# A change to a kernel

A Trainium2 kernel in raw Bass. Each change is traced through the code before it is run; then its result is given, and at the end why.

## The inputs

From the reference program:

~~~python
kernel_name = 'mk_conv_preact_d4_conv_nchw96_45f794'
~~~

The reference program's inputs, by name, type and shape:

~~~text
x: float32 [2, 96, 48, 48]
L0_conv_in_proj_w: float32 [384, 96]
L0_conv_conv_w: float32 [192, 1, 3, 3]
L0_conv_conv_b: float32 [192]
L0_conv_x_proj_w: float32 [4, 38, 192]
L0_conv_dt_proj_w: float32 [4, 192, 6]
L0_conv_dt_proj_b: float32 [4, 192]
L0_conv_A_log: float32 [4, 192, 16]
L0_conv_Ds: float32 [4, 192]
L0_conv_ln_g: float32 [192]
L0_conv_ln_b: float32 [192]
L0_conv_c1_w: float32 [384, 192, 1, 1]
L0_conv_c1_b: float32 [384]
L0_conv_bn1_g: float32 [384]
L0_conv_bn1_b: float32 [384]
L0_conv_bn1_m: float32 [384]
L0_conv_bn1_v: float32 [384]
L0_conv_c2_w: float32 [384, 1, 3, 3]
L0_conv_c2_b: float32 [384]
L0_conv_bn2_g: float32 [384]
L0_conv_bn2_b: float32 [384]
L0_conv_bn2_m: float32 [384]
L0_conv_bn2_v: float32 [384]
L0_conv_c3_w: float32 [96, 384, 1, 1]
L0_conv_c3_b: float32 [96]
L0_conv_se1_w: float32 [48, 96]
L0_conv_se1_b: float32 [48]
L0_conv_se2_w: float32 [96, 48]
L0_conv_se2_b: float32 [96]
L1_conv_weight: float32 [96, 96, 96]
L1_conv_bias: float32 [96]
L1_conv_mask: float32 [96, 96, 96]
L2_conv_diff_metric: float32 [96, 2, 2]
L3_conv_conv0_w: float32 [32, 32, 3, 3]
L3_conv_conv0_b: float32 [32]
L3_conv_conv05_w: float32 [64, 64, 1, 1]
L3_conv_conv05_b: float32 [64]
L3_conv_conv1_w: float32 [64, 64, 1, 1]
L3_conv_conv1_b: float32 [64]
L3_conv_conv2_w: float32 [96, 96, 3, 3]
L3_conv_conv2_b: float32 [96]
L3_conv_alpha_w1: float32 [8, 32]
L3_conv_alpha_b1: float32 [8]
L3_conv_alpha_w2: float32 [1, 8]
L3_conv_alpha_b2: float32 [1]
L3_conv_gfreq_w1: float32 [8, 32]
L3_conv_gfreq_b1: float32 [8]
L3_conv_gfreq_w2: float32 [128, 8]
L3_conv_gfreq_b2: float32 [128]
L3_conv_gsp_w1: float32 [8, 32]
L3_conv_gsp_b1: float32 [8]
L3_conv_gsp_w2: float32 [64, 8]
L3_conv_gsp_b2: float32 [64]
L3_conv_gfft_w1: float32 [8, 32]
L3_conv_gfft_b1: float32 [8]
L3_conv_gfft_w2: float32 [128, 8]
L3_conv_gfft_b2: float32 [128]
~~~

## The kernel

This version passes the check below. Parts that the changes do not touch are left out, as marked.

~~~python
from contextlib import ExitStack
import math
import numpy as np
import concourse.bass as bass
from concourse import mybir
F32 = mybir.dt.float32
BF16 = mybir.dt.bfloat16
I32 = mybir.dt.int32
ALU = mybir.AluOpType
ACT = mybir.ActivationFunctionType
AX = mybir.AxisListType
B, C, H, W = 2, 96, 48, 48
L = H * W
# ... lines 14 to 17 left out
CH = 8 * W
NC = L // CH
BANK = 512
SEG = 2 * CH
NSEG = L // SEG
PW = W + 2
# ... lines 24 to 28 left out
C3 = C // 3
HID = 8
UH = W // 2 + 1
class Steps:
    def __init__(self, eng, sem):
        self.eng, self.sem, self.n = eng, sem, 0
# ... lines 35 to 40 left out
    def sb(name, shape, dt=F32):
        return ctx.enter_context(nc.sbuf_tensor(f"{tag}_{name}", shape, dt))
    def sem(name):
        s = ctx.enter_context(nc.semaphore(f"{tag}_{name}"))
        numbers.append(s.num)
        return s
# ... lines 47 to 57 left out
def by_image(ap):
    return ap.rearrange("p (h w) -> p h w", w=W)
# ... lines 60 to 70 left out
def group_norm(nc, tag, X, ps, gavg, st, outs, eps=1e-5):
    with ExitStack() as ctx:
        sb, sem = space(nc, ctx, tag)
        bn = sb("bn", [C, B, NC, 6])
        d, sq, var, t1, t2 = (sb(n, [C, B]) for n in ("d", "sq", "var", "t1", "t2"))
        s_dve, s_stat, s_mean, s_spread, s_var, s_inv, s_root = map(
            sem, ("dve", "stat", "mean", "spread", "var", "inv", "root"))
# ... lines 78 to 115 left out
def load(nc, tag, pairs):
    with ExitStack() as ctx:
        _, sem = space(nc, ctx, tag)
        s_in = sem("in")
        block = ctx.enter_context(nc.Block())
        @block.sync
        def _(sp):
            for dst, src in pairs:
                sp.dma_start(dst, src).then_inc(s_in, 16)
            sp.wait_ge(s_in, 16 * len(pairs))
def l0_project(nc, a, XG, ps, XI, Z, ahead):
    with ExitStack() as ctx:
        sb, sem = space(nc, ctx, "l0p")
# ... lines 129 to 134 left out
        s_in, s_pad, s_mm, s_ev, s_silu, s_tap, s_first, s_prod, s_sum = map(
            sem, "in pad mm ev silu tap first prod sum".split())
# ... lines 137 to 220 left out
def l0_steps(nc, a, ps, XI, Z, d, w_bc, w_dt, w_up, al):
    with ExitStack() as ctx:
        sb, sem = space(nc, ctx, "l0s")
# ... lines 224 to 228 left out
        P = sb("P", [128, L])
# ... lines 230 to 235 left out
        s_in, s_na, s_dt, s_pa, s_pd, s_bc, s_bce, s_hi, s_mid, s_lo, s_rest, s_xt = map(
            sem, "in na dt pa pd bc bce hi mid lo rest xt".split())
        s_x, s_ab, s_e, s_ln, s_wm, s_q, s_a, s_dl, s_vv = map(sem, "x ab e ln wm q a dl vv".split())
        s_out, s_pin, s_pair, s_pout = map(sem, "out pin pair pout".split())
# ... lines 240 to 488 left out
def l0_scan(nc, a, ps, ident, d):
    with ExitStack() as ctx:
        sb, sem = space(nc, ctx, "l0c")
# ... lines 492 to 503 left out
        s_in = [sem(f"in{i}") for i in range(2)]
# ... lines 505 to 510 left out
        PB, PC, PY = 0, SEG, 3 * BANK
# ... lines 512 to 569 left out
        def _(pe):
            def spread(rows, at, j, done):
                i, n = (j // N) % 2, j % N
                t = j // (N * NSEG * K)
                for lo, hi in pieces(at):
                    mm = pe.matmul(ps[:, lo:hi], sel[:, t % 2, n * 128:(n + 1) * 128], rows[:, i, lo - at:hi - at],
                                   start=True, stop=True)
                mm.then_inc(done, 1)
# ... lines 578 to 723 left out
def l0_norm(nc, a, ps, Z, Y, d, ahead):
    with ExitStack() as ctx:
        sb, sem = space(nc, ctx, "l0n")
# ... lines 727 to 735 left out
        s_in, s_dve, s_mean, s_yc, s_sq, s_var, s_eps, s_inv, s_root, s_rep, s_n, s_aff, s_add = map(
# ... lines 737 to 803 left out
        def _(dve):
# ... lines 805 to 807 left out
            for j, (t, k) in enumerate(adds):
# ... lines 809 to 815 left out
                if k == 1:
                    ins = dve.scalar_tensor_tensor(dst, src, dsum[:, t:t + 1], dst, ALU.add, ALU.add)
                else:
                    ins = dve.tensor_tensor(dst, src, dst, ALU.add)
                ins.then_inc(s_add, 1)
            for q in range(T * NC):
# ... lines 822 to 824 left out
                cs = slice(c * CH, (c + 1) * CH)
                dve.tensor_tensor(iv[:, t, cs], Y[:, t, cs], ps[:, o:o + CH], ALU.subtract).then_inc(s_yc, 1)
            for c in range(NC):
                cs = slice(c * CH, (c + 1) * CH)
                dve.wait_ge(s_var, c + 1)
                dve.tensor_scalar(var[:, cs], ps[0:B, c * BANK:c * BANK + CH], 1e-5, None, ALU.add).then_inc(s_eps, 1)
            for c in range(NC):
                cs = slice(c * CH, (c + 1) * CH)
                dve.wait_ge(s_eps, c + 1)
                dve.reciprocal(root[:, cs], var[:, cs]).then_inc(s_inv, 1)
            def normalise(c):
                for t in range(T):
                    q = c * T + t
                    dve.wait_ge(s_rep, q + 1)
                    cs = slice(c * CH, (c + 1) * CH)
                    dve.tensor_tensor(yk[:, t, cs], ps[:, (q % 8) * BANK:(q % 8) * BANK + CH], iv[:, t, cs], ALU.mult
                                      ).then_inc(s_n, 1)
            for c in range(NC + 1):
                if c < NC:
                    normalise(c)
                if c:
                    cs = slice((c - 1) * CH, c * CH)
# ... lines 847 to 849 left out
def l0_ffn(nc, ps, X, U, acc, w):
# ... lines 851 to 855 left out
    with ExitStack() as ctx:
        sb, sem = space(nc, ctx, "l0f")
# ... lines 858 to 864 left out
        to = sb("to", [C, B, L])
        m, s1, s2 = sb("m", [C, B, NC]), sb("s1", [C // 2, B]), sb("s2", [C, B])
        mean = sb("mean", [C, B])
        (s_dve, s_inv, s_root, s_bn, s_pad, s_c1, s_ev, s_tap, s_t3, s_c3, s_o, s_m, s_h, s_s1, s_g, s_e
         ) = map(sem, "dve inv root bn pad c1 ev tap t3 c3 o m h s1 g e".split())
        s_first, s_prod, s_sum = map(sem, "first prod sum".split())
# ... lines 871 to 914 left out
        def _(act):
            act.wait_ge(s_inv, 1)
            act.activation(sc[:, :, :], t1[:, :, :], ACT.Sqrt).then_inc(s_root, 1)
            act.wait_ge(s_bn, 1)
            act.wait_ge(s_pad, 3)
            def stage(j):
# ... lines 921 to 923 left out
                for c in range(NC):
                    act.wait_ge(s_c1, NC * j + c + 1)
                    act.activation(pad[:, j % 3, 1 + 8 * c:9 + 8 * c, 1:1 + W],
                                   ps[:, c * BANK:c * BANK + CH].rearrange("p (h w) -> p h w", w=W), ACT.Relu,
                                   scale=sc[:, 0, ot:ot + 1], bias=bi[:, 0, ot:ot + 1]).then_inc(s_ev, 1)
# ... lines 929 to 937 left out
            def finish(j):
# ... lines 939 to 942 left out
                act.activation(t3[:, ot, :], acc[:, j % 3, :], ACT.Relu, scale=sc[:, 1, ot:ot + 1],
                               bias=bi[:, 1, ot:ot + 1]).then_inc(s_t3, 1)
            def out(b):
                for c in range(NC):
# ... lines 947 to 949 left out
                    act.activation(to[:, b, c * CH:(c + 1) * CH], ps[0:C, o:o + CH], ACT.Identity,
                                   bias=c3b[:, :], accum_out=m[:, b, c:c + 1]).then_inc(s_o, 1)
# ... lines 952 to 961 left out
            act.activation(s1[:, :], ps[0:C // 2, 6 * BANK:6 * BANK + B], ACT.Relu, bias=seb[0:C // 2, 0:1]).then_inc(s_s1, 1)
            act.wait_ge(s_g, 1)
            act.activation(s2[:, :], ps[0:C, 7 * BANK:7 * BANK + B], ACT.Sigmoid, bias=seb[:, 1:2]).then_inc(s_e, 1)
        @block.vector
        def _(dve):
            step = Steps(dve, s_dve)
            for i in range(3):
                dve.memset(pad[:, i, :, :], 0.0).then_inc(s_pad, 1)
# ... lines 970 to 972 left out
            dve.wait_ge(s_root, 1)
# ... lines 974 to 994 left out
            dve.tensor_scalar(mean[:, :], mean[:, :], 1.0 / L, None, ALU.mult).then_inc(s_m, 1)
# ... lines 996 to 1011 left out
def l1_pairs(nc, a, ps, X, pad, d):
    with ExitStack() as ctx:
        sb, sem = space(nc, ctx, "l1")
        wa = sb("wa", [128, PT, C])
        bias = sb("bias", [C, 1])
        rows, p = sb("rows", [C, B, PW, W]), sb("p", [C, B, L])
# ... lines 1018 to 1021 left out
        s_w, s_edge, s_sum, s_sump, s_p, s_prod, s_used, s_out = map(
            sem, "w edge sum sump p prod used out".split())
# ... lines 1024 to 1036 left out
        def _(sp):
            sp.dma_start(wa[:, :, :], d["pairs"]).then_inc(s_w, 16)
            sp.dma_start(bias[:, :], a["l1b"]).then_inc(s_w, 16)
# ... lines 1040 to 1068 left out
        def _(dve):
            for b in range(B):
                dve.memset(pad[:, b, 0:PW:PW - 1, :], 0.0)
                ins = dve.memset(pad[:, b, 1:1 + H, 0:PW:PW - 1], 0.0)
            ins.then_inc(s_edge, 1)
            dve.memset(credit[:, 0:1], 0.0).then_inc(s_out, 1)
# ... lines 1075 to 1079 left out
            with dve.Fori(0, B) as b:
# ... lines 1081 to 1090 left out
                dve.scalar_tensor_tensor(xb, banks(ps, 0, NC)[0:C], bias[:, :], xb, ALU.add, ALU.add
                                         ).then_inc(s_out, 1)
            dve.wait_ge(s_out, B + 1)
        @block.tensor
        def _(pe):
            pe.wait_ge(s_w, 32)
            with pe.Fori(0, B) as b:
                pe.wait_ge(s_out, b + 1)
# ... lines 1099 to 1106 left out
RAD = KS // 2
DW = W + 2 * RAD
HH = H // 2
HL = HH * W
DT = 2 * B * C // 128
DVE_TAPS, POOL_TAPS = 37, 19
def l2_diffuse(nc, a, ps, X, pad, ident):
# ... lines 1114 to 1129 left out
        lo = g * C
# ... lines 1131 to 1135 left out
    with ExitStack() as ctx:
        sb, sem = space(nc, ctx, "l2")
# ... lines 1138 to 1143 left out
        rows = sb("rows", [128, DT, HH + 2 * RAD, DW])
# ... lines 1145 to 1147 left out
        s_in, s_edge, s_dve, s_r2, s_q, s_ex, s_root, s_kern, s_diag, s_tap, s_ptap, s_pe, s_sum, s_all, s_back = map(
            sem, "in edge dve r2 q ex root kern diag tap ptap pe sum all back".split())
        s_prod = sem("prod")
        s_rows = [sem(f"rows{i}") for i in range(DT)]
        block = ctx.enter_context(nc.Block())
        def half(tile, tl):
# ... lines 1154 to 1167 left out
        def _(pool):
            for b in range(B):
                for lo, hi in ((0, RAD), (RAD + H, DW)):
                    pool.memset(pad[:, b, lo:hi, :], 0.0)
                    ins = pool.memset(pad[:, b, RAD:RAD + H, lo:hi], 0.0)
                ins.then_inc(s_edge, 1)
# ... lines 1174 to 1182 left out
        def _(act):
# ... lines 1184 to 1186 left out
            act.activation(root[:, :, :], q[:, :, :], ACT.Sqrt).then_inc(s_root, 1)
# ... lines 1188 to 1207 left out
        def _(dve):
# ... lines 1209 to 1226 left out
            dve.wait_ge(s_root, 1)
# ... lines 1228 to 1246 left out
            for tl in range(DT):
# ... lines 1248 to 1250 left out
                for i, tap in enumerate(dve_taps):
                    dy, dx = divmod(tap, KS)
                    src = rows[:, tl, dy:dy + HH, dx:dx + W]
                    if i == 0:
                        ins = dve.tensor_scalar(sums, src, kern[:, tl, tap:tap + 1], None, ALU.mult)
                    else:
                        dve.wait_ge(s_tap, count)
                        ins = dve.scalar_tensor_tensor(sums, src, kern[:, tl, tap:tap + 1], sums, ALU.mult, ALU.add)
                    ins.then_inc(s_tap, 1)
# ... lines 1260 to 1280 left out
HC = 4 * HID
O_SP, O_AL, O_FR, O_FF = 0, 2 * C3, 2 * C3 + 1, 2 * C3 + 1 + 4 * C3
GO = O_FF + 4 * C3
# ... lines 1284 to 1290 stand in the diff
        w1, b1 = sb("w1", [C, HC]), sb("b1", [HC, 1])
        w2, b2 = sb("w2", [HC, GO]), sb("b2", [1, GO])
        one = sb("one", [1, C3])
        hid = sb("hid", [HC, B])
        row = sb("row", [1, B, GO])
        wt = sb("wt", [128, 2, 2 * C3])
        w0 = sb("w0", [3 * C3, B, 3, C3])
        gate = sb("gate", [128, 2, 2 * C3])
        gate0 = sb("gate0", [3 * C3, B, C3])
        lv = sb("lv", [128, H])
        al = sb("al", [128, 1])
        turns, fr = sb("turns", [128, 2, H]), sb("fr", [128, 2, H])
        whole_t = sb("whole", [128, 2, H], I32)
# ... lines 1304 to 1310 stand in the diff
        @block.sync
        def _(sp):
# ... lines 1313 to 1320 stand in the diff
            sp.wait_ge(s_x, 16)
            for f in range(2):
                for b in range(B):
# ... lines 1324 to 1335 stand in the diff
        @block.gpsimd
# ... lines 1337 to 1349 stand in the diff
            pe.wait_ge(s_gap, 1)
            pe.matmul(ps[0:HC, 0:B], w1[:, :], gap[:, :], start=True, stop=True).then_inc(s_hid, 1)
            pe.wait_ge(s_hs, 1)
# ... lines 1353 to 1374 left out
        def _(act):
            act.wait_ge(s_in, 16 * NIN)
            act.wait_ge(s_hid, 1)
            act.activation(hid[:, :], ps[0:HC, 0:B], ACT.Relu, bias=b1[:, :]).then_inc(s_hs, 1)
# ... lines 1379 to 1390 left out
            act.activation(cs[:, :, :], fr[:, :, :], ACT.Sin, scale=2.0 * math.pi * (1.0 - 1e-7)).then_inc(s_cs, 1)
        @block.vector
        def _(dve):
            step = Steps(dve, s_dve)
            step(dve.memset(one[:, :], 1.0))
            step(dve.tensor_tensor(gap[:, :], st["mv"][:, :, 0], st["rstd"][:, :], ALU.mult))
# ... lines 1397 to 1404 stand in the diff
            step(dve.tensor_scalar(turns[:, 1, :], turns[:, 0, :], 0.25, None, ALU.add))
            step(dve.tensor_copy(whole_t[:, :, :], turns[:, :, :]))
            step(dve.tensor_copy(fr[:, :, :], whole_t[:, :, :]))
# ... lines 1408 to 1411 left out
            for p, b, rows in groups:
                step(dve.tensor_tensor(wg[rows, :, :, b, :], gate[rows, :, :].rearrange("p f (q o) -> p f q o", q=2),
                                       wt[rows, :, :].rearrange("p f (q o) -> p f q o", q=2), ALU.mult))
            step(dve.tensor_scalar(ws[:, 0, :, :], wg[:, 0, 1, :, :], -1.0, None, ALU.mult))
            step(dve.tensor_scalar(ws[:, 1, :, :], wg[:, 0, 0, :, :], 1.0, None, ALU.mult))
            for b in range(B):
                for i in range(3):
# ... lines 1419 to 1430 stand in the diff
        Z, V = sb("Z", [128, H, H]), sb("V", [128, H, H])
        v1, v2 = sb("v1", [128, 2, FJ * H]), sb("v2", [128, 2, FJ * H])
        Fz, Mz = sb("Fz", [128, H, UH]), sb("Mz", [128, H, UH])
# ... lines 1434 to 1448 stand in the diff
            return q_c0 <= q < q_c1 or q_fr <= q < q_mx
        def evac_count(q):
            return sum(by_dve(i) == by_dve(q) for i in range(q + 1))
        def bank(q, n):
# ... lines 1453 to 1466 stand in the diff
        def _(pe):
            def free(q):
                if q >= 8:
                    pe.wait_ge(s_ed if by_dve(q - 8) else s_ea, evac_count(q - 8))
# ... lines 1471 to 1493 stand in the diff
                free(q_c1 + i)
# ... lines 1495 to 1515 stand in the diff
                pe.matmul(ps[:, bank(q_mx + i, (hi - lo) * UH)], wg[:, 1, :, :, :].rearrange("p q b o -> p (q b o)"),
                          Fz[:, lo:hi, :].rearrange("p u k -> p (u k)"), start=True, stop=True).then_inc(s_mm, 1)
        @block.scalar
# ... lines 1519 to 1537 stand in the diff
                               ACT.Identity, bias=bw1[:, :]).then_inc(s_ea, 1)
        @block.vector
        def _(dve):
            step = Steps(dve, s_ph)
            step(dve.tensor_copy(csz[0:BC, :, :], cs[0:BC, :, :]))
# ... lines 1543 to 1546 left out
            def along_k(i):
                return cs[:, i, :].unsqueeze(1).to_broadcast([128, H, H])
            def phase(dst, t, i, op):
                step(dve.tensor_tensor(u1[:, :, :], along_j(t, i), along_k(1), ALU.mult))
                step(dve.tensor_tensor(u2[:, :, :], along_j(t, 1 - i), along_k(0), ALU.mult))
# ... lines 1552 to 1564 stand in the diff
                    dve.wait_ge(s_v, i - 1)
                for k, (dst, P, done) in enumerate(((v1, PA, s_m1), (v2, PB, s_m2))):
                    q = q_fr + 2 * i + k
                    dve.wait_ge(s_mm, q + 1)
# ... lines 1569 to 1577 stand in the diff
        Vj = sb("Vj", [D2, C3, 2, H])
        Mu = sb("Mu", [D2, C3, 2, UH])
        ei2 = sb("ei2", [D2, D2])
# ... lines 1581 to 1584 left out
        P2, F = sb("P2", [D2, C3, W]), sb("F", [D2, C3, W])
        cat = sb("cat", [C, B, PW, PW])
        w2 = sb("w2", [C, TAPS, C])
# ... lines 1588 to 1605 stand in the diff
            return q_1 <= q < q_2
        def evac_count(q):
            return sum(by_dve(i) == by_dve(q) for i in range(q + 1))
        def bank(q, n):
            return slice(q % 8 * BANK, q % 8 * BANK + n)
        @block.sync
        def _(sp):
            sp.dma_start(b0[:, :], a["cb0"]).then_inc(s_b0, 16)
# ... lines 1614 to 1627 left out
            def to_cat(i, lo, hi):
                for b in range(B):
                    r0 = C3 * (2 if i else 1)
                    sp.dma_start(interior(cat[r0 + lo:r0 + hi, b, :, :]),
# ... lines 1632 to 1646 stand in the diff
            sp.wait_ge(s_M, 16 * 2 * B)
            sp.wait_ge(s_cat, 16 * B * (2 + len(K2)))
        @block.gpsimd
        def _(pool):
            pool.memset(cat[:, :, 0:PW:PW - 1, :], 0.0).then_inc(s_edge, 1)
            pool.memset(cat[:, :, 1:1 + H, 0:PW:PW - 1], 0.0).then_inc(s_edge, 1)
        @block.tensor
        def _(pe):
            def free(q):
                if q >= 8 + q_c:
# ... lines 1657 to 1669 stand in the diff
                free(q_3 + i)
                for c in range(lo, hi):
                    o = (q_3 + i) % 8 * BANK + (c - lo) * D2
                    mm = pe.matmul(ps[0:D2, o:o + D2], Vj[:, c, :, :].rearrange("p q k -> p (q k)"), ei2[:, :],
                                   start=True, stop=True)
                mm.then_inc(s_mm, 1)
            for i, (lo, hi) in enumerate(K3):
                free(q_4 + i)
                pe.wait_ge(s_ea, evac_count(q_3 + i))
# ... lines 1679 to 1681 left out
                mm.then_inc(s_mm, 1)
            pe.wait_ge(s_M, 16 * 2 * B)
            for i, (lo, hi) in enumerate(K1):
# ... lines 1685 to 1689 left out
                mm.then_inc(s_mm, 1)
            for i, (lo, hi) in enumerate(K2):
                free(q_2 + i)
                pe.wait_ge(s_ed, evac_count(q_1 + (hi - 1) // N1))
                for c in range(lo, hi):
                    o = (q_2 + i) % 8 * BANK + (c - lo) * 2 * W
                    for s in range(2):
# ... lines 1697 to 1702 stand in the diff
                free(q_c + n)
                for i in range(TAPS):
                    dy, dx = divmod(i, 3)
                    mm = pe.matmul(ps[0:C, bank(q_c + n, CH)], w2[:, i, :],
                                   cat[:, b, dy + 8 * c:dy + 8 * c + 8, dx:dx + W], start=(i == 0),
                                   stop=(i == TAPS - 1))
                mm.then_inc(s_c2, 1)
# ... lines 1710 to 1721 stand in the diff
                         ).then_inc(s_ea, 1)
            for i, (lo, hi) in enumerate(K3):
                act.wait_ge(s_mm, q_4 + i + 1)
                act.activation(O[:, lo:hi, :, :].rearrange("p c q w -> p (c q w)"),
                               ps[0:D2, bank(q_4 + i, (hi - lo) * D2)], ACT.Square).then_inc(s_ea, 1)
            for g in range(2):
# ... lines 1728 to 1737 stand in the diff
                lo, hi = HALF * g, HALF * (g + 1)
                dve.wait_ge(s_ea, evac_count(q_4 + half_done[g]))
                dve.tensor_tensor(P2[:, lo:hi, :], O[:, lo:hi, 0, :], O[:, lo:hi, 1, :], ALU.add).then_inc(s_sum, 1)
            for i, (lo, hi) in enumerate(K1):
                dve.wait_ge(s_mm, q_1 + i + 1)
                dve.tensor_copy(A4[:, lo:hi, :, :].rearrange("p c s n -> p (c s n)"),
                                ps[0:Q2, bank(q_1 + i, (hi - lo) * 2 * D2)]).then_inc(s_ed, 1)
            dve.wait_ge(s_in, 16 * NIN)
            for n in range(B * NC):
                b, c = divmod(n, NC)
                dve.wait_ge(s_c2, n + 1)
# ... lines 1749 to 1755 stand in the diff
        sb, _ = space(nc, ctx, "l3")
        w0g = sb("w0g", [3 * C3, B, 3, C3])
        G0 = sb("G0", [3 * C3, B, PW, W])
# ... lines 1759 to 1775 stand in the diff
        ps = ctx.enter_context(nc.psum_tensor("ps", [128, 8 * BANK], F32))
        X = sb("X", [C, B, L])
        gavg = sb("gavg", [C, C])
        ident = sb("ident", [128, 128])
        st = {"mv": sb("mv", [C, B, 2]), "rstd": sb("rstd", [C, B]), "shift": sb("shift", [C, B])}
        load(nc, "x", [(X[:, :, :], x.rearrange("b c h w -> c b (h w)")), (gavg[:, :], a["gavg"]),
                       (ident[:, :], a["ident"])])
        pairs = nc.dram_tensor("pairs", (128, PT, C), F32).ap()
        if 0 in layers:
            d = {"dlt": nc.dram_tensor("dlt", (K * T, 128, L), F32).ap(),
# ... lines 1786 to 1789 left out
                 "pairs": pairs, "bc": nc.dram_tensor("bc", (K, 2, 3 * B * N, L), BF16).ap()}
            with ExitStack() as l0:
                sb0, _ = space(nc, l0, "l0")
                Z = sb0("Z", [128, T, L])
                with ExitStack() as early:
                    sb1, _ = space(nc, early, "l0e")
                    XI = sb1("XI", [128, T, L])
                    w = {n: sb1(n, a[n].shape) for n in ("w_bc", "w_dt", "A", "w_up")}
                    with ExitStack() as first:
                        XG = space(nc, first, "l0x")[0]("XG", [C, B, L])
# ... lines 1800 to 1807 left out
        if 1 in layers:
            with ExitStack() as l1:
                pad = space(nc, l1, "l1g")[0]("pad", [C, B, PW, PW])
                group_norm(nc, "gn1", X, ps, gavg, st, [interior(pad[:, b, :, :]) for b in range(B)])
                d = {"pairs": pairs, "po": nc.dram_tensor("po", (B, 128 + C, L), F32).ap()}
                l1_pairs(nc, a, ps, X, pad, d)
        if 2 in layers:
            with ExitStack() as l2:
                pad = space(nc, l2, "l2g")[0]("pad", [C, B, DW, DW])
# ... lines 1817 to 1824 stand in the diff
def layout(v):
    f = np.float32
    a = {}
    c = np.arange(C)
    a["gavg"] = ((c[:, None] // 3 == c[None, :] // 3) / 3).astype(f)
# ... lines 1830 to 1845 left out
    for t in range(T):
        for k in range(K):
            w_up[k, B * R, t, k] = db[:, t, k]
        for b in range(B):
            rows = image[t] == b
# ... lines 1851 to 1901 left out
def transform_basis(n):
# ... lines 1903 to 1907 left out
    P = np.zeros((n, n))
# ... lines 1909 to 1925 left out
def layout3(v, a):
# ... lines 1927 to 1938 left out
    wt = np.zeros((2, B, C3, 2, 2 * C3), f)
    bw = np.zeros((2, 2, B, C3), f)
# ... lines 1941 to 1947 stand in the diff
    a["cb0"], a["cb2"] = v[p + "conv0_b"].reshape(C3, 1), v[p + "conv2_b"].reshape(C, 1)
    lv = np.arange(H)
    lv[-1] = H
    a["lv"] = np.broadcast_to(lv.astype(f), (128, H))
    e = np.roll(transform_basis(H).astype(f).astype(np.float64), H // 2, axis=1)
    ef, ei = e.T.astype(f), e.astype(f)
    def blocks(m):
        r, n = m.shape
# ... lines 1956 to 1970 stand in the diff
    c, s = wk * np.cos(half.T), wk * np.sin(half.T)
    iw = np.stack([np.concatenate([c, -s]), np.concatenate([-s, -c])], 1).astype(f)
    a["iw2"] = np.stack([blocks(iw[:, i]) for i in range(2)], 1)
# ... lines 1974 to 1990 left out
~~~

## The check

Each version is built for the chip and then run in the instruction-level simulator with its race detector on. The run must end, and the outputs must be finite and agree with the reference within bounds. A version can fail by a data race, a semaphore race, a deadlock, NaN or inf, wrong values, a read of memory that it has not written, or a refusal by the build. The simulator fills memory that was never written with NaN and refuses most reads of bytes that still belong to an earlier tile. The race detector takes semaphore waits and drains, with what follows from them, as order. Queue order serves between TensorE's matmuls and transposes, except in the row-tile case below; on another engine it does not order a compute instruction's write after an earlier compute instruction's read, whatever the distance. It also counts as data races, when nothing orders them, two engines on one PSUM bank and 32-partition quadrant, reads included; two matmuls from different row tiles of one tiling mode into one bank and quadrant; and two Pool instructions in which different Q7 cores both read or both write the same 16 partitions, the cores being counted from each operand's start partition. A wait on an engine's compute instruction covers its earlier compute instructions. Most reads of SBUF or PSUM bytes last written under another tensor's name are refused, padding included.

## Change 1, to the kernel above

~~~diff
--- before.py
+++ after.py
@@ -1284,7 +1284,7 @@
 BC = B * C3
 FJ = 10
 FCH = [(j, min(j + FJ, H)) for j in range(0, H, FJ)]
-def l3_gates(nc, a, ps, st, wg, ws, bws, bw, w0g, cs, d, XG, G0, tr):
+def l3_gates(nc, a, ps, st, wg, ws, w0g, cs, d, XG, G0, tr):
     with ExitStack() as ctx:
         sb, sem = space(nc, ctx, "l3g")
         gap = sb("gap", [C, B])
@@ -1304,7 +1304,7 @@
         (s_in, s_dve, s_gap, s_hid, s_hs, s_row, s_rs, s_gate, s_gs, s_als, s_fr, s_cs, s_x
          ) = map(sem, "in dve gap hid hs row rs gate gs als fr cs x".split())
         s_tr, s_zero, s_pad, s_spread = map(sem, "tr zero pad spread".split())
-        NIN = 8
+        NIN = 7
         NTR = 4
         block = ctx.enter_context(nc.Block())
         groups = [(p, b, slice(BC * p + C3 * b, BC * p + C3 * b + C3)) for p in range(2) for b in range(B)]
@@ -1313,8 +1313,7 @@
             sp.dma_start(d["g"].rearrange("c b l -> c (b l)"), XG[C3:C, :, :].rearrange("c b l -> c (b l)")
                          ).then_inc(s_x, 16)
             for dst, src in ((w1[:, :], "w1"), (b1[:, :], "b1"), (w2[:, :], "w2"), (b2[:, :], "b2"),
-                             (wt[:, :, :], "wt"), (w0[:, :, :, :], "w0"), (lv[:, :], "lv"),
-                             (bw[:, :, :], "bw")):
+                             (wt[:, :, :], "wt"), (w0[:, :, :, :], "w0"), (lv[:, :], "lv")):
                 sp.dma_start(dst, a[src]).then_inc(s_in, 16)
             for name in ("ef2", "fh2", "ef", "fw"):
                 sp.dma_start(tr[name][tuple(slice(None) for _ in tr[name].shape)], a[name]).then_inc(s_tr, 16)
@@ -1324,12 +1323,12 @@
                     sp.dma_start(tr["xh"][H * b:H * b + H, f, :, :],
                                  d["g"][C3 * f:C3 * f + C3, b, :].rearrange("c (h w) -> h c w", w=W)
                                  ).then_inc(s_tr, 16)
-            sp.wait_ge(s_zero, 3)
+            sp.wait_ge(s_zero, 1)
             for i in range(3):
-                lo, hi = max(0, i - 1), W + min(0, i - 1)
+                lo, hi = max(0, 1 - i), L - max(0, i - 1)
                 for b in range(B):
-                    sp.dma_start(G0[C3 * i:C3 * i + C3, b, 1:1 + H, lo + 1 - i:hi + 1 - i],
-                                 by_image(XG[0:C3, b, :])[:, :, lo:hi]).then_inc(s_spread, 16)
+                    sp.dma_start(G0[C3 * i:C3 * i + C3, b, :, :].rearrange("c h w -> c (h w)")[:, W + lo:W + hi],
+                                 XG[0:C3, b, lo + i - 1:hi + i - 1]).then_inc(s_spread, 16)
             sp.wait_ge(s_in, 16 * NIN)
             sp.wait_ge(s_tr, 16 * (NTR + 2 * B))
             sp.wait_ge(s_spread, 96)
@@ -1337,13 +1336,14 @@
         def _(pool):
             pool.memset(G0[:, :, 0:PW:PW - 1, :], 0.0).then_inc(s_zero, 1)
             pool.wait_ge(s_zero, 1)
+            pool.memset(tr["A1"][:, :, :, :], 0.0).then_inc(s_pad, 1)
+            pool.memset(tr["A2"][:, :, :, :], 0.0).then_inc(s_pad, 1)
+            pool.wait_ge(s_pad, 2)
+            pool.wait_ge(s_spread, 96)
             pool.memset(G0[0:C3, :, 1:1 + H, 0:1], 0.0).then_inc(s_zero, 1)
             pool.wait_ge(s_zero, 2)
             pool.memset(G0[2 * C3:3 * C3, :, 1:1 + H, W - 1:W], 0.0).then_inc(s_zero, 1)
             pool.wait_ge(s_zero, 3)
-            pool.memset(tr["A1"][:, :, :, :], 0.0).then_inc(s_pad, 1)
-            pool.memset(tr["A2"][:, :, :, :, :], 0.0).then_inc(s_pad, 1)
-            pool.wait_ge(s_pad, 2)
         @block.tensor
         def _(pe):
             pe.wait_ge(s_in, 16 * NIN)
@@ -1397,8 +1397,6 @@
             dve.tensor_tensor(gap[:, :], gap[:, :], st["shift"][:, :], ALU.add).then_inc(s_gap, 1)
             step(dve.memset(wg[:, :, :, :, :], 0.0))
             dve.wait_ge(s_in, 16 * NIN)
-            step(dve.tensor_scalar(bws[:, 0, :], bw[:, 1, :], -1.0, None, ALU.mult))
-            step(dve.tensor_scalar(bws[:, 1, :], bw[:, 0, :], 1.0, None, ALU.mult))
             dve.wait_ge(s_als, 1)
             step(dve.tensor_scalar(al[:, :], al[:, :], 0.8, 0.1, ALU.mult, ALU.add))
             step(dve.tensor_scalar(turns[:, 0, :], lv[:, :], al[:, 0:1], 0.25, ALU.mult, ALU.mult))
@@ -1419,12 +1417,12 @@
                     ins = dve.tensor_tensor(w0g[:, b, i, :], gate0[:, b, :], w0[:, b, i, :], ALU.mult)
             step(ins)
             dve.wait_ge(s_cs, 1)
-def l3_forward(nc, a, ps, wg, ws, bws, bw, cs, d, tr):
+def l3_forward(nc, a, ps, wg, ws, cs, d, tr):
     with ExitStack() as ctx:
         sb, sem = space(nc, ctx, "l3f")
         xh, ef2, fh2, ef, fw, A1, A2 = (tr[n] for n in ("xh", "ef2", "fh2", "ef", "fw", "A1", "A2"))
-        e11 = sb("e11", [1, H * H])
-        bw1 = sb("bw1", [128, 1])
+        e11 = sb("e11", [128, H, H])
+        bw1, bwc = sb("bw1", [128, 1]), sb("bwc", [128, 2])
         csz = sb("csz", [128, 2, H])
         PZ, PA, PB = (sb(n, [128, H, H]) for n in ("PZ", "PA", "PB"))
         u1, u2 = sb("u1", [128, H, H]), sb("u2", [128, H, H])
@@ -1434,15 +1432,18 @@
         s_in, s_mm, s_ea, s_ed, s_ph, s_m1, s_m2, s_v, s_vst, s_mst = map(
             sem, "in mm ea ed ph m1 m2 v vst mst".split())
         block = ctx.enter_context(nc.Block())
-        N0, N1 = 5, 2
+        HW2 = H // 2
+        N0, N1 = 10, 5
         R0 = [(c, min(c + N0, C3)) for c in range(0, C3, N0)]
         R1 = [(c, min(c + N1, C3)) for c in range(0, C3, N1)]
+        JC = [(j, min(j + 5, HW2)) for j in range(0, HW2, 5)]
+        OFF = (0, 64)
         MU = 20
         MX = [(u, min(u + MU, H)) for u in range(0, H, MU)]
         nf = len(FCH)
         q_r0, q_r1 = 0, len(R0)
         q_c0 = q_r1 + len(R1)
-        q_c1 = q_c0 + nf
+        q_c1 = q_c0 + len(JC)
         q_fr = q_c1 + len(MX)
         q_mx = q_fr + 2 * nf
         def by_dve(q):
@@ -1453,14 +1454,16 @@
             return slice(q % 8 * BANK, q % 8 * BANK + n)
         @block.sync
         def _(sp):
-            sp.dma_start(e11[:, :], a["e11"]).then_inc(s_in, 16)
+            sp.dma_start(e11[:, :, :], a["e11"].to_broadcast([128, H * H]).rearrange("p (j k) -> p j k", k=H)
+                         ).then_inc(s_in, 16)
             sp.dma_start(bw1[:, :], a["bw1"]).then_inc(s_in, 16)
+            sp.dma_start(bwc[:, :], a["bwc"]).then_inc(s_in, 16)
             for i, (lo, hi) in enumerate(FCH):
                 sp.wait_ge(s_v, i + 1)
                 sp.dma_start(d["V"][:, lo:hi, :], V[:, lo:hi, :]).then_inc(s_vst, 16)
             sp.wait_ge(s_ea, evac_count(q_mx + len(MX) - 1))
             sp.dma_start(d["M"], Mz[:, :, :]).then_inc(s_mst, 16)
-            sp.wait_ge(s_in, 32)
+            sp.wait_ge(s_in, 48)
             sp.wait_ge(s_vst, 16 * nf)
             sp.wait_ge(s_mst, 16)
         @block.tensor
@@ -1471,23 +1474,27 @@
             for i, (lo, hi) in enumerate(R0):
                 free(q_r0 + i)
                 for c in range(lo, hi):
-                    o = (q_r0 + i) % 8 * BANK + (c - lo) * 2 * H
-                    mm = pe.matmul(ps[0:W, o:o + 2 * H], xh[:, 0, c, :], ef2[:, :], start=True, stop=True)
+                    o = (q_r0 + i) % 8 * BANK + (c - lo) * H
+                    for g, r in enumerate(OFF):
+                        mm = pe.matmul(ps[r:r + W, o:o + H], xh[:, 0, c, :], ef2[:, H * g:H * g + H],
+                                       start=True, stop=True)
                 mm.then_inc(s_mm, 1)
             for i, (lo, hi) in enumerate(R1):
                 free(q_r1 + i)
                 for c in range(lo, hi):
-                    o = (q_r1 + i) % 8 * BANK + (c - lo) * 4 * H
-                    mm = pe.matmul(ps[0:W, o:o + 4 * H], xh[:, 1, c, :], fh2[:, :], start=True, stop=True)
+                    o = (q_r1 + i) % 8 * BANK + (c - lo) * 2 * H
+                    for g, r in enumerate(OFF):
+                        mm = pe.matmul(ps[r:r + W, o:o + 2 * H], xh[:, 1, c, :], fh2[:, 2 * H * g:2 * H * g + 2 * H],
+                                       start=True, stop=True)
                 mm.then_inc(s_mm, 1)
             pe.wait_ge(s_ea, evac_count(q_r1 - 1))
-            for i, (lo, hi) in enumerate(FCH):
+            for i, (lo, hi) in enumerate(JC):
                 free(q_c0 + i)
                 for j in range(lo, hi):
-                    o = (q_c0 + i) % 8 * BANK + (j - lo) * H
+                    o = (q_c0 + i) % 8 * BANK + (j - lo) * 2 * H
                     for q in range(2):
-                        mm = pe.matmul(ps[BC * q:BC * q + BC, o:o + H], A1[:, :, :, j].rearrange("p b c -> p (b c)"),
-                                       ef[:, :], start=True, stop=True)
+                        mm = pe.matmul(ps[BC * q:BC * q + BC, o:o + 2 * H],
+                                       A1[:, :, :, j].rearrange("p b c -> p (b c)"), ef[:, :], start=True, stop=True)
                 mm.then_inc(s_mm, 1)
             pe.wait_ge(s_ea, evac_count(q_c0 - 1))
             for i, (lo, hi) in enumerate(MX):
@@ -1495,21 +1502,16 @@
                 for u in range(lo, hi):
                     o = (q_c1 + i) % 8 * BANK + (u - lo) * UH
                     for q in range(2):
-                        for s in range(2):
-                            mm = pe.matmul(ps[BC * q:BC * q + BC, o:o + UH],
-                                           A2[:, :, :, s, u].rearrange("p b c -> p (b c)"),
-                                           fw[:, s, UH * q:UH * q + UH], start=(s == 0), stop=(s == 1))
+                        mm = pe.matmul(ps[BC * q:BC * q + BC, o:o + UH], A2[:, :, :, u].rearrange("p b c -> p (b c)"),
+                                       fw[:, UH * q:UH * q + UH], start=True, stop=True)
                 mm.then_inc(s_mm, 1)
-            pe.wait_ge(s_in, 32)
+            pe.wait_ge(s_ed, evac_count(q_c1 - 1))
             for i, (lo, hi) in enumerate(FCH):
                 n = (hi - lo) * H
-                pe.wait_ge(s_ed, evac_count(q_c0 + i))
-                for w, b, q in ((wg[:, 0, :, :, :], bw, q_fr + 2 * i), (ws[:, :, :, :], bws, q_fr + 2 * i + 1)):
+                for w, q in ((wg[:, 0, :, :, :], q_fr + 2 * i), (ws[:, :, :, :], q_fr + 2 * i + 1)):
                     free(q)
                     pe.matmul(ps[:, bank(q, n)], w.rearrange("p q b o -> p (q b o)"),
-                              Z[:, lo:hi, :].rearrange("p j k -> p (j k)"), start=True, stop=False)
-                    pe.matmul(ps[:, bank(q, n)], b[:, :, :].rearrange("p q n -> p (q n)"), e11[:, lo * H:hi * H],
-                              start=False, stop=True).then_inc(s_mm, 1)
+                              Z[:, lo:hi, :].rearrange("p j k -> p (j k)"), start=True, stop=True).then_inc(s_mm, 1)
             pe.wait_ge(s_ea, evac_count(q_fr - 1))
             for i, (lo, hi) in enumerate(MX):
                 free(q_mx + i)
@@ -1519,19 +1521,23 @@
         def _(act):
             for i, (lo, hi) in enumerate(R0):
                 act.wait_ge(s_mm, q_r0 + i + 1)
-                act.copy(A1[0:W, :, lo:hi, :].rearrange("p b c h -> p c b h"),
-                         ps[0:W, bank(q_r0 + i, (hi - lo) * 2 * H)].rearrange("p (c b h) -> p c b h", b=B, h=H)
-                         ).then_inc(s_ea, 1)
+                for r in OFF:
+                    ins = act.copy(A1[r:r + W, :, lo:hi, :].rearrange("p b c h -> p c b h"),
+                                   ps[r:r + W, bank(q_r0 + i, (hi - lo) * H)].rearrange(
+                                       "p (c b h) -> p c b h", b=B, h=HW2))
+                ins.then_inc(s_ea, 1)
             for i, (lo, hi) in enumerate(R1):
                 act.wait_ge(s_mm, q_r1 + i + 1)
-                act.copy(A2[0:W, :, lo:hi, :, :].rearrange("p b c i h -> p c b (i h)"),
-                         ps[0:W, bank(q_r1 + i, (hi - lo) * 4 * H)].rearrange("p (c b n) -> p c b n", b=B, n=2 * H)
-                         ).then_inc(s_ea, 1)
+                for r in OFF:
+                    ins = act.copy(A2[r:r + W, :, lo:hi, :].rearrange("p b c h -> p c b h"),
+                                   ps[r:r + W, bank(q_r1 + i, (hi - lo) * 2 * H)].rearrange(
+                                       "p (c b h) -> p c b h", b=B, h=H))
+                ins.then_inc(s_ea, 1)
             for i, (lo, hi) in enumerate(MX):
                 act.wait_ge(s_mm, q_c1 + i + 1)
                 act.copy(Fz[:, lo:hi, :].rearrange("p u k -> p (u k)"), ps[:, bank(q_c1 + i, (hi - lo) * UH)]
                          ).then_inc(s_ea, 1)
-            act.wait_ge(s_in, 32)
+            act.wait_ge(s_in, 48)
             for i, (lo, hi) in enumerate(MX):
                 act.wait_ge(s_mm, q_mx + i + 1)
                 act.activation(Mz[:, lo:hi, :].rearrange("p u k -> p (u k)"), ps[:, bank(q_mx + i, (hi - lo) * UH)],
@@ -1552,13 +1558,18 @@
                 step(dve.tensor_tensor(dst[:, :, :], u1[:, :, :], u2[:, :, :], op))
             phase(PZ, csz, 1, ALU.subtract)
             phase(PA, cs, 1, ALU.subtract)
-            for i, (lo, hi) in enumerate(FCH):
+            for i, (lo, hi) in enumerate(JC):
                 dve.wait_ge(s_mm, q_c0 + i + 1)
-                dve.scalar_tensor_tensor(Z[:, lo:hi, :].rearrange("p j k -> p (j k)"),
-                                         ps[:, bank(q_c0 + i, (hi - lo) * H)], float(H),
-                                         PZ[:, lo:hi, :].rearrange("p j k -> p (j k)"), ALU.mult, ALU.mult
+                dve.scalar_tensor_tensor(Z[:, 2 * lo:2 * hi, :].rearrange("p j k -> p (j k)"),
+                                         ps[:, bank(q_c0 + i, (hi - lo) * 2 * H)], float(H),
+                                         PZ[:, 2 * lo:2 * hi, :].rearrange("p j k -> p (j k)"), ALU.mult, ALU.mult
                                          ).then_inc(s_ed, 1)
             phase(PB, cs, 0, ALU.add)
+            dve.wait_ge(s_in, 48)
+            step(dve.tensor_scalar(bwc[0:BC, 1:2], bwc[0:BC, 1:2], -1.0, None, ALU.mult))
+            step(dve.tensor_scalar(u1[:, :, :], PA[:, :, :], bwc[:, 0:1], None, ALU.mult))
+            step(dve.scalar_tensor_tensor(u1[:, :, :], PB[:, :, :], bwc[:, 1:2], u1[:, :, :], ALU.mult, ALU.add))
+            step(dve.tensor_tensor(u1[:, :, :], u1[:, :, :], e11[:, :, :], ALU.mult))
             for i, (lo, hi) in enumerate(FCH):
                 n, s = (hi - lo) * H, i % 2
                 if i >= 2:
@@ -1569,9 +1580,10 @@
                     dve.tensor_tensor(dst[:, s, 0:n], ps[:, bank(q, n)], P[:, lo:hi, :].rearrange("p j k -> p (j k)"),
                                       ALU.mult).then_inc(s_ed, 1)
                 dve.wait_ge(s_ed, evac_count(q_fr + 2 * i + 1))
-                dve.tensor_tensor(V[:, lo:hi, :].rearrange("p j k -> p (j k)"), v1[:, s, 0:n], v2[:, s, 0:n], ALU.add
-                                  ).then_inc(s_v, 1)
-def l3_inverse(nc, a, ps, X, G0, w0g, d):
+                step(dve.tensor_tensor(v1[:, s, 0:n], v1[:, s, 0:n], v2[:, s, 0:n], ALU.add))
+                dve.tensor_tensor(V[:, lo:hi, :].rearrange("p j k -> p (j k)"), v1[:, s, 0:n],
+                                  u1[:, lo:hi, :].rearrange("p j k -> p (j k)"), ALU.add).then_inc(s_v, 1)
+def l3_inverse(nc, a, ps, X, G0, w0g, d, out):
     with ExitStack() as ctx:
         sb, sem = space(nc, ctx, "l3i")
         D2, Q2 = 2 * H, 4 * UH
@@ -1588,18 +1600,20 @@
         b0, b2 = sb("b0", [C3, 1]), sb("b2", [C, 1])
         s_b0, s_in, s_V, s_M, s_edge, s_mm, s_ea, s_ed, s_sum, s_root, s_c2, s_x = map(
             sem, "b0 in V M edge mm ea ed sum root c2 x".split())
-        s_pst, s_fst, s_cat = map(sem, "pst fst cat".split())
+        s_cat, s_out = map(sem, "cat out".split())
+        s_pst, s_fst = [sem(f"pst{i}") for i in range(2)], [sem(f"fst{i}") for i in range(4)]
         NIN = 5
         block = ctx.enter_context(nc.Block())
         N3, N1, N2 = 5, 2, 4
         K3 = [(c, min(c + N3, C3)) for c in range(0, C3, N3)]
         K1 = [(c, min(c + N1, C3 // 2)) for c in range(0, C3 // 2, N1)]
         K2 = [(c, min(c + N2, C3 // 2)) for c in range(0, C3 // 2, N2)]
-        q_3 = B * NC
+        q_3 = NC
         q_4 = q_3 + len(K3)
         q_1 = q_4 + len(K3)
         q_2 = q_1 + len(K1)
-        q_c = q_2 + len(K2)
+        q_0 = (0, q_2 + len(K2))
+        q_c = q_0[1] + NC
         HALF = C3 // 2
         half_done = [next(i for i, (lo, hi) in enumerate(K3) if hi >= HALF * (g + 1)) for g in range(2)]
         def by_dve(q):
@@ -1632,15 +1646,17 @@
                                  d["o"][i, H * b:H * b + H, lo:hi, :].rearrange("h c w -> c h w")).then_inc(s_cat, 16)
             for g in range(2):
                 lo, hi = HALF * g, HALF * (g + 1)
-                sp.wait_ge(s_root, g + 1)
-                sp.dma_start(d["o"][0, :, lo:hi, :], P2[:, lo:hi, :]).then_inc(s_pst, 16)
-                sp.wait_ge(s_pst, 16 * (g + 1))
+                sp.wait_ge(s_pst[g], 16)
                 to_cat(0, lo, hi)
             for i, (lo, hi) in enumerate(K2):
-                sp.wait_ge(s_ea, evac_count(q_2 + i))
-                sp.dma_start(d["o"][1, :, 2 * lo:2 * hi, :], F[:, 2 * lo:2 * hi, :]).then_inc(s_fst, 16)
-                sp.wait_ge(s_fst, 16 * (i + 1))
+                sp.wait_ge(s_fst[i], 16)
                 to_cat(1, 2 * lo, 2 * hi)
+            for n in range(B * NC):
+                b, c = divmod(n, NC)
+                sp.wait_ge(s_x, n + 1)
+                sp.dma_start(out[b].rearrange("c h w -> c (h w)")[:, c * CH:(c + 1) * CH],
+                             X[:, b, c * CH:(c + 1) * CH]).then_inc(s_out, 16)
+            sp.wait_ge(s_out, 16 * B * NC)
             sp.wait_ge(s_b0, 16)
             sp.wait_ge(s_in, 16 * NIN)
             sp.wait_ge(s_V, 16 * 2 * B)
@@ -1657,13 +1673,15 @@
                     pe.wait_ge(s_x, q - 7 - q_c)
                 elif q >= 8:
                     pe.wait_ge(s_ed if by_dve(q - 8) else s_ea, evac_count(q - 8))
-            for q in range(B * NC):
-                b, c = divmod(q, NC)
-                free(q)
-                for i in range(3):
-                    mm = pe.matmul(ps[0:C3, bank(q, CH)], w0g[:, b, i, :], G0[:, b, i + 8 * c:i + 8 * c + 8, 0:W],
-                                   start=(i == 0), stop=(i == 2))
-                mm.then_inc(s_mm, 1)
+            def conv0(b):
+                for c in range(NC):
+                    q = q_0[b] + c
+                    free(q)
+                    for i in range(3):
+                        mm = pe.matmul(ps[0:C3, bank(q, CH)], w0g[:, b, i, :],
+                                       G0[:, b, i + 8 * c:i + 8 * c + 8, 0:W], start=(i == 0), stop=(i == 2))
+                    mm.then_inc(s_mm, 1)
+            conv0(0)
             pe.wait_ge(s_V, 16 * 2 * B)
             pe.wait_ge(s_in, 16 * NIN)
             for i, (lo, hi) in enumerate(K3):
@@ -1697,6 +1715,8 @@
                         mm = pe.matmul(ps[0:D2, o:o + 2 * W], A4[:, c, s, :], iw2[:, s, :],
                                        start=(s == 0), stop=(s == 1))
                 mm.then_inc(s_mm, 1)
+            conv0(1)
+            pe.wait_ge(s_ea, evac_count(q_c - 1))
             pe.wait_ge(s_cat, 16 * B * (2 + len(K2)))
             for n in range(B * NC):
                 b, c = divmod(n, NC)
@@ -1710,12 +1730,14 @@
         @block.scalar
         def _(act):
             act.wait_ge(s_b0, 16)
-            for q in range(B * NC):
-                b, c = divmod(q, NC)
-                act.wait_ge(s_mm, q + 1)
-                act.activation(cat[0:C3, b, 1 + 8 * c:9 + 8 * c, 1:1 + W],
-                               ps[0:C3, bank(q, CH)].rearrange("p (h w) -> p h w", w=W), ACT.Identity, bias=b0[:, :]
-                               ).then_inc(s_ea, 1)
+            def conv0(b):
+                for c in range(NC):
+                    q = q_0[b] + c
+                    act.wait_ge(s_mm, q + 1)
+                    act.activation(cat[0:C3, b, 1 + 8 * c:9 + 8 * c, 1:1 + W],
+                                   ps[0:C3, bank(q, CH)].rearrange("p (h w) -> p h w", w=W), ACT.Identity, bias=b0[:, :]
+                                   ).then_inc(s_ea, 1)
+            conv0(0)
             for i, (lo, hi) in enumerate(K3):
                 act.wait_ge(s_mm, q_3 + i + 1)
                 act.copy(A3[:, lo:hi, :].rearrange("p c n -> p (c n)"), ps[0:D2, bank(q_3 + i, (hi - lo) * D2)]
@@ -1728,10 +1750,15 @@
                 lo, hi = HALF * g, HALF * (g + 1)
                 act.wait_ge(s_sum, g + 1)
                 act.activation(P2[:, lo:hi, :], P2[:, lo:hi, :], ACT.Sqrt, scale=1.0 / (H * W)).then_inc(s_root, 1)
+                act.wait_ge(s_root, g + 1)
+                act.dma_start(d["o"][0, :, lo:hi, :], P2[:, lo:hi, :]).then_inc(s_pst[g], 16)
             for i, (lo, hi) in enumerate(K2):
                 act.wait_ge(s_mm, q_2 + i + 1)
                 act.copy(F[:, 2 * lo:2 * hi, :].rearrange("p c w -> p (c w)"), ps[0:D2, bank(q_2 + i, (hi - lo) * 2 * W)]
                          ).then_inc(s_ea, 1)
+                act.wait_ge(s_ea, evac_count(q_2 + i))
+                act.dma_start(d["o"][1, :, 2 * lo:2 * hi, :], F[:, 2 * lo:2 * hi, :]).then_inc(s_fst[i], 16)
+            conv0(1)
         @block.vector
         def _(dve):
             for g in range(2):
@@ -1749,7 +1776,7 @@
                 xs = X[:, b, c * CH:(c + 1) * CH]
                 dve.scalar_tensor_tensor(xs, ps[0:C, bank(q_c + n, CH)], b2[:, :], xs, ALU.add, ALU.add
                                          ).then_inc(s_x, 1)
-def l3(nc, a, ps, X, gavg, st):
+def l3(nc, a, ps, X, gavg, st, out):
     d = {"g": nc.dram_tensor("g3", (2 * C3, B, L), F32).ap(), "V": nc.dram_tensor("V", (128, H, H), F32).ap(),
          "M": nc.dram_tensor("M", (128, H, UH), F32).ap(), "o": nc.dram_tensor("o3", (2, B * H, C3, W), F32).ap()}
     with ExitStack() as ctx:
@@ -1759,17 +1786,16 @@
         with ExitStack() as spectral:
             sb1, _ = space(nc, spectral, "l3w")
             wg, ws = sb1("wg", [128, 2, 2, B, C3]), sb1("ws", [128, 2, B, C3])
-            bw, bws = sb1("bw", [1, 2, BC]), sb1("bws", [1, 2, BC])
             cs = sb1("cs", [128, 2, H])
             tr = {"xh": sb1("xh", [B * H, 2, C3, W]), "ef2": sb1("ef2", [2 * H, 2 * H]),
-                  "fh2": sb1("fh2", [2 * H, 4 * H]), "ef": sb1("ef", [128, H]), "fw": sb1("fw", [128, 2, 2 * UH]),
-                  "A1": sb1("A1", [128, B, C3, H]), "A2": sb1("A2", [128, B, C3, 2, H])}
+                  "fh2": sb1("fh2", [2 * H, 4 * H]), "ef": sb1("ef", [128, 2 * H]), "fw": sb1("fw", [128, 2 * UH]),
+                  "A1": sb1("A1", [128, B, C3, H // 2]), "A2": sb1("A2", [128, B, C3, H])}
             with ExitStack() as early:
                 XG = space(nc, early, "l3x")[0]("XG", [C, B, L])
                 group_norm(nc, "gn3", X, ps, gavg, st, [by_image(XG[:, b, :]) for b in range(B)])
-                l3_gates(nc, a, ps, st, wg, ws, bws, bw, w0g, cs, d, XG, G0, tr)
-            l3_forward(nc, a, ps, wg, ws, bws, bw, cs, d, tr)
-        l3_inverse(nc, a, ps, X, G0, w0g, d)
+                l3_gates(nc, a, ps, st, wg, ws, w0g, cs, d, XG, G0, tr)
+            l3_forward(nc, a, ps, wg, ws, cs, d, tr)
+        l3_inverse(nc, a, ps, X, G0, w0g, d, out)
 def program(nc, a, x, out, layers=(0, 1, 2, 3)):
     with ExitStack() as ctx:
         sb, _ = space(nc, ctx, "net")
@@ -1817,8 +1843,9 @@
                 group_norm(nc, "gn2", X, ps, gavg, st, [interior(pad[:, b, :, :], RAD) for b in range(B)])
                 l2_diffuse(nc, a, ps, X, pad, ident)
         if 3 in layers:
-            l3(nc, a, ps, X, gavg, st)
-        load(nc, "out", [(out.rearrange("b c h w -> c b (h w)"), X[:, :, :])])
+            l3(nc, a, ps, X, gavg, st, out)
+        else:
+            load(nc, "out", [(out.rearrange("b c h w -> c b (h w)"), X[:, :, :])])
 def row_tiles(x):
     x = np.concatenate([x] * B, axis=0)
     return np.ascontiguousarray(np.moveaxis(x.reshape(T, 128, *x.shape[1:]), 0, 1))
@@ -1941,7 +1968,8 @@
     for i, name in enumerate(("conv05", "conv1")):
         wt[:, :, :, i] = v[p + name + "_w"].reshape(2 * C3, 2, 1, C3).transpose(1, 2, 3, 0)
         bw[i] = v[p + name + "_b"].reshape(2, 1, C3)
-    a["wt"], a["bw"], a["bw1"] = wt.reshape(128, 2, 2 * C3), bw[0].reshape(1, 2, BC), bw[1].reshape(128, 1)
+    a["wt"], a["bw1"] = wt.reshape(128, 2, 2 * C3), bw[1].reshape(128, 1)
+    a["bwc"] = np.stack([bw[0].reshape(128), bw[0, ::-1].reshape(128)], 1)
     w0 = v[p + "conv0_w"].transpose(3, 1, 2, 0).reshape(3 * C3, 1, 3, C3)
     a["w0"] = np.repeat(w0, B, axis=1)
     a["cw2"] = v[p + "conv2_w"].transpose(1, 2, 3, 0).reshape(C, TAPS, C)
@@ -1956,15 +1984,18 @@
         two = np.zeros((2, r, 2, n), f)
         two[0, :, 0], two[1, :, 1] = m, m
         return two.reshape(2 * r, 2 * n)
-    def padded(m):
-        return np.concatenate([m, np.zeros((128 - m.shape[0],) + m.shape[1:], f)])
-    a["ef"], a["ef2"], a["ei2"] = padded(ef), blocks(ef), blocks(ei)
+    def spread(m0, m1):
+        rows = np.zeros((2, 64, m0.shape[1]), f)
+        rows[0, 0:H], rows[1, 0:H] = m0, m1
+        return rows.reshape(128, -1)
+    a["ef"], a["ei2"] = spread(*np.split(blocks(ef), 2)), blocks(ei)
+    a["ef2"] = blocks(ef).reshape(2 * H, B, H // 2, 2).transpose(0, 3, 1, 2).reshape(2 * H, 2 * H)
     a["e11"] = np.outer(e.sum(1), e.sum(1)).reshape(1, H * H).astype(f)
     i, k = np.arange(H), np.arange(UH)
     full, half = 2 * np.pi * np.outer(i, i) / H, 2 * np.pi * np.outer(i, k) / W
-    a["fh2"] = blocks(np.concatenate([np.cos(full), -np.sin(full)], 1).astype(f))
-    a["fw"] = padded(np.stack([np.concatenate([np.cos(half), -np.sin(half)], 1),
-                               np.concatenate([np.sin(half), np.cos(half)], 1)], 1).astype(f))
+    fh = np.concatenate([np.cos(full), -np.sin(full)], 1).astype(f)
+    a["fh2"] = blocks(fh).reshape(2 * H, B, 2, H).transpose(0, 2, 1, 3).reshape(2 * H, 4 * H)
+    a["fw"] = spread(np.concatenate([np.cos(half), -np.sin(half)], 1), np.concatenate([np.sin(half), np.cos(half)], 1))
     ih = np.concatenate([np.cos(full), np.sin(full)], 1).astype(f)
     a["ih2"] = blocks(ih).reshape(2 * H, B, 2, H).transpose(0, 2, 1, 3).reshape(2 * H, 4 * H)
     wk = np.where((k == 0) | (k == W // 2), 1.0, 2.0)[:, None] / (H * W)
~~~

### Trace

1. Inventory, in diff order.
- `l3_gates`: `bw`/`bws` dropped, `NIN` 8 to 7. The G0 interior is filled by flat DMAs, and the column zeroing moves after `s_spread` 96. A1/A2 are memset earlier, and A2 becomes 4-D.
- `l3_forward`: `e11` becomes [128,H,H], and `bwc` [128,2] is new. R0/R1 matmuls now write partitions 0 and 64. Chunk list `JC` appears, the A2 pair of matmuls becomes one, and the bias matmuls become DVE work in `u1`.
- `l3_inverse`: conv0 is split by image, and `q_3`, `q_0`, `q_c` change. `s_pst`/`s_fst` become lists, the stores move to the scalar queue, and output stores move inside.
- `l3`, `program`, `layout3`: shapes and host tables.

2. Load count. The tuple holds w1, b1, w2, b2, wt, w0, lv: 7 DMAs, 112 increments, and `16 * NIN` = 112. It agrees.

3. G0 fill, with C3=32, W=48, L=2304, PW=50. For i=0, lo=1, hi=2304: destination flat 49..2351, source 0..2302. For i=1: destination 48..2351, source 0..2303. For i=2, lo=0, hi=2303: destination 48..2350, source 1..2303. Lengths match. Element 48 of i=0 and element 2351 of i=2 are left to the memsets `1:1 + H, 0:1` and `W - 1:W`, which also erase the wrapped values. Rows 0 and 49 (flat 0..47, 2352..2399) are disjoint from every DMA. No byte stays unwritten.

4. Do column memsets race with these DMAs? Pool runs `pool.wait_ge(s_spread, 96)` first, and 3·2 DMAs give exactly 96. The Trainium skill's DMA page says only the full count means landed, and this is the full count. Sync needs only `s_zero` 1, from Pool's first memset, so no cycle forms. The A1 and A2 memsets both start at partition 0, so the cores match, and `s_pad` 2 follows. Closed.

5. R0. N0=10 gives 4 groups. Each c takes 48 columns, so 480 at most; the last group (30,32) takes 96. `ps[0:48]` and `ps[64:112]` are legal column starts with M=48. `xh[:, 0, c, :]` has K=96 from partition 0 for both, so there is one row tile. `start=True` clears quadrants 0,1 or 2,3 only. `ef2` is reshaped (96,B,24,2) and transposed to (parity,b,24), so columns 48g..48g+47 hold (b,j') for row 2j'+g. ACT reads "(c b h)" with h=24 and writes A1[r:r+48]. Only the second copy increments, and a wait on it covers the first.

6. R1. N1=5 gives 7 groups, 96 columns per c, 480 at most. `fh2` transposes to (re/im,b,48), and the slice `2 * H * g` is right. A1/A2 partitions 48..63 and 112..127 keep the Pool zeros, so the 128-row contractions read written data.

7. Queue numbers: q_r1=4, q_c0=11, JC=(0,5),(5,10),(10,15),(15,20),(20,24), so q_c1=16, q_fr=19, q_mx=29, end 32. In c0, `ef` is `spread` of the halves of `blocks(ef)`: rows 0..47 feed columns 0..47, rows 64..111 feed 48..95. Output for j is (g,k), which is Z row 2j+g, matching `Z[:, 2 * lo:2 * hi, :]`; the last group writes 40..47. Banks hold 480 columns. `free(11)` waits q=3, ACT count 4.

8. A2 contraction: rows 0..47 hold cos/-sin against the real part, rows 64..111 sin/cos against the imaginary. This is the old two-step sum in one matmul. `fw` is [128,50], and 20·25=500 fits a bank.

9. Could a mixing matmul read Z early? The per-chunk wait went, but `pe.wait_ge(s_ed, evac_count(q_c1 - 1))` is count 5, all of Z. DVE reaches those evacuations without needing mixing matmuls, so there is no deadlock. Later `free(27)` waits q=19, and `free(24)` waits q=16 on ACT. Banks stay guarded.

10. Bias. Old V held e11·(bw·PA + bws·PB), with bws = (-bw[1], bw[0]). `bwc[:,1]` is bw reversed over q, then partitions 0..63 are negated: the same. `bwc` and `e11` have three loads with `bw1`, and DVE waits 48 before use. `e11` broadcasts its one row to 128 partitions; its slot already had 9216 B per partition and does not grow. `u1` is free after phase PB, since `step` orders the chain; the `gap` pair in the gates shows `step` waits after its instruction. Sync and ACT waits also move to 48.

11. V loop, i=2, s=0. `dve.wait_ge(s_v, 1)` covers V of chunk 0, the last reader of v1 slot 0; the stepped add that read v2 precedes it. After both products, `s_ed` is awaited, the stepped in-place add follows, then V = v1+u1 with `s_v`. Ordered.

12. Inverse numbering: q_3=6, q_4=13, q_1=20, q_2=28, q_0=(0,32), q_c=38. ACT increments in order 6+7+7=20, then 4, then 6: 30. `evac_count(28)` is 21 and `evac_count(37)` is 30, matching the issue order, since sqrt uses `s_root`. DVE owns 20..27. PE order equals q order. `free(32)` needs DVE q=24, `free(36)` needs ACT q=28, `free(38)` needs q=30, and `free(46)` needs `s_x` 1.

13. Does the final convolution see image 1 of conv0? `pe.wait_ge(s_ea, evac_count(q_c - 1))` requires 30, all of conv0's cat writes. The cat borders are unchanged; their `s_edge` wait is in left-out lines and unchanged too.

14. Scalar-queue stores. P2: `act.wait_ge(s_root, g + 1)` precedes the DMA. F: `act.wait_ge(s_ea, evac_count(q_2 + i))` precedes it. Each has its own semaphore, and sync waits 16 before reading `d["o"]`. K2 has 4 groups, matching 4 `s_fst`. P2 halves are disjoint, so the g=1 sqrt does not touch g=0's source. ACT never waits on a later sync action.

15. Output: sync waits `s_x` n+1, stores that X chunk, and finally waits 192 = 12·16. X chunks are not rewritten. All s_cat loads are issued earlier on sync, so PE can progress. Coverage is 2·6·384 columns, the whole output.

16. Forecast. No fault was found. The riskiest new access is the convolution reading cat of image 1, closed by the `s_ea` 30 wait; next is the G0 column zeroing, closed by `s_spread` 96. A pass is expected, with residual doubt over left-out lines.

Verdict before the run: it passes the check (chance of passing: 88 in 100).

### Result

The version passed the check. It also gave the right result on a Trainium2 chip.

## Why change 1 passed

A near version failed with a semaphore race:

~~~text
SemaphoreRace: SP (I-23031) waits for semaphore $172 l3i_pst >= 16, which can be met by Activation (I-23444) (incremented it to 16) and also by Activation (I-23448) (incremented it to 32): on hardware the wait may pass after either.
~~~

From that version to this one:

~~~diff
--- before.py
+++ after.py
@@ -1601,5 +1601,6 @@
         s_b0, s_in, s_V, s_M, s_edge, s_mm, s_ea, s_ed, s_sum, s_root, s_c2, s_x = map(
             sem, "b0 in V M edge mm ea ed sum root c2 x".split())
-        s_pst, s_fst, s_cat, s_out = map(sem, "pst fst cat out".split())
+        s_cat, s_out = map(sem, "cat out".split())
+        s_pst, s_fst = [sem(f"pst{i}") for i in range(2)], [sem(f"fst{i}") for i in range(4)]
         NIN = 5
         block = ctx.enter_context(nc.Block())
@@ -1646,8 +1647,8 @@
             for g in range(2):
                 lo, hi = HALF * g, HALF * (g + 1)
-                sp.wait_ge(s_pst, 16 * (g + 1))
+                sp.wait_ge(s_pst[g], 16)
                 to_cat(0, lo, hi)
             for i, (lo, hi) in enumerate(K2):
-                sp.wait_ge(s_fst, 16 * (i + 1))
+                sp.wait_ge(s_fst[i], 16)
                 to_cat(1, 2 * lo, 2 * hi)
             for n in range(B * NC):
@@ -1751,5 +1752,5 @@
                 act.activation(P2[:, lo:hi, :], P2[:, lo:hi, :], ACT.Sqrt, scale=1.0 / (H * W)).then_inc(s_root, 1)
                 act.wait_ge(s_root, g + 1)
-                act.dma_start(d["o"][0, :, lo:hi, :], P2[:, lo:hi, :]).then_inc(s_pst, 16)
+                act.dma_start(d["o"][0, :, lo:hi, :], P2[:, lo:hi, :]).then_inc(s_pst[g], 16)
             for i, (lo, hi) in enumerate(K2):
                 act.wait_ge(s_mm, q_2 + i + 1)
@@ -1757,5 +1758,5 @@
                          ).then_inc(s_ea, 1)
                 act.wait_ge(s_ea, evac_count(q_2 + i))
-                act.dma_start(d["o"][1, :, 2 * lo:2 * hi, :], F[:, 2 * lo:2 * hi, :]).then_inc(s_fst, 16)
+                act.dma_start(d["o"][1, :, 2 * lo:2 * hi, :], F[:, 2 * lo:2 * hi, :]).then_inc(s_fst[i], 16)
             conv0(1)
         @block.vector
~~~

The easiest place to break is the move of the `d["o"]` stores from the sync queue to the scalar queue. Before the change, sync issued each store and met `sp.wait_ge(s_pst, 16 * (g + 1))` before issuing the next, so one count served safely. Now Activation issues both P2 stores. Between them it waits only on `s_sum` and `s_root`, never on a store's completion.

The near version kept one `s_pst`. Its message says SP's wait for `l3i_pst >= 16` can be met by Activation (I-23444) and also by (I-23448), which raises it to 32. These are evidently the stores from `.then_inc(s_pst, 16)` for g = 0 and g = 1.

The passing version makes `sem(f"pst{i}")` for two stores, and sync waits `s_pst[g]` at 16, which only store g can supply. `s_fst` had the same shape over four stores and is split likewise. The message does not name it, so a race there is likely and not run alone.

The deciding rule fits the message: when two stores in flight raise one semaphore by 16 each, an increment that a wait does not count must be ordered after the wait or after the increments that the wait counts, and here the other store's increment is ordered after neither. The Trainium skill's DMA page gives the chip's reason. Completions are not FIFO per issuing engine, and two DMAs in flight on one semaphore can fill a count before the first has landed. `to_cat` could then load stale bytes of `d["o"]`. That harm was not run on a chip.

The trace in hindsight. Step 14 decided it: "Each has its own semaphore, and sync waits 16 before reading". It closes the very fault of the near version, though it does not spell out that a shared count would race. Step 16 ranked the `cat` read and the G0 columns as riskier, while the near run shows that the store semaphores were a real trap.

The recount gives 96 for `s_spread`, 5 Z evacuations before mixing, 21 and 30 for `s_ea`, and 192 for `s_out`.

Steps 10 and 11 rest on the left-out body of `Steps`, and step 13 on the left-out `s_edge` wait. The result settles those doubts for this version, in the simulator, and the chip run gave right values.

To carry over. When DMA stores move to another queue and their issuer no longer waits for each completion before the next, check that each increment a wait does not count is ordered after that wait or after the increments it counts, or give each store in flight its own semaphore.
